# A change to a kernel

A Trainium2 kernel in raw Bass. Each change is traced through the code before it is run; then its result is given, and at the end why.

## The inputs

From the reference program:

~~~python
kernel_name = 'mk_adj_preln_d4_adj_r2_8af697'
~~~

The reference program's inputs, by name, type and shape:

~~~text
x: float32 [128, 64, 384]
adj: float32 [128, 64, 64]
L0_gnn_Wq: float32 [384, 384]
L0_gnn_Wk: float32 [384, 384]
L0_gnn_Wv: float32 [384, 384]
L0_gnn_bv: float32 [384]
L0_gnn_Wo: float32 [384, 384]
L0_gnn_bo: float32 [384]
L1_gnn_W_left: float32 [2, 384, 384]
L1_gnn_W_right: float32 [2, 384, 384]
L1_gnn_W_lin: float32 [2, 384, 384]
L1_gnn_b_lin: float32 [2, 384]
L1_gnn_ln_a: float32 [2, 384]
L1_gnn_ln_b: float32 [2, 384]
L2_gnn_Wl: float32 [2, 384, 384]
L2_gnn_bl: float32 [2, 384]
L2_gnn_Ws: float32 [2, 384, 384]
L2_gnn_bs: float32 [2, 384]
L2_gnn_Wr: float32 [2, 384, 384]
L2_gnn_br: float32 [2, 384]
L2_gnn_ln_w: float32 [2, 384]
L2_gnn_ln_b: float32 [2, 384]
L3_gnn_Wq: float32 [384, 384]
L3_gnn_bq: float32 [384]
L3_gnn_Wk: float32 [384, 384]
L3_gnn_bk: float32 [384]
L3_gnn_Wv: float32 [384, 384]
L3_gnn_bv: float32 [384]
L3_gnn_beta: float32 []
~~~

## The kernel

This version passes the check below. Parts that the changes do not touch are left out, as marked.

~~~python
from contextlib import ExitStack
import concourse.bass as bass
from concourse import mybir
F32 = mybir.dt.float32
F32R = mybir.dt.float32r
ALU = mybir.AluOpType
ACT = mybir.ActivationFunctionType
AX = mybir.AxisListType
P = 128
GRAPHS, NODES, D = 128, 64, 384
KC = D // P
ROWS = GRAPHS * NODES
TILES = 4
# ... lines 14 to 20 left out
BIG = 9.0e15
# ... lines 22 to 31 left out
class Steps:
    def __init__(self, engine, sem, per):
        self.engine, self.sem, self.per, self.n, self.base = engine, sem, per, 0, 0
    def mark(self, instruction):
        instruction.then_inc(self.sem, 1)
        self.n += 1
    def catch_up(self):
        self.engine.wait_ge(self.sem, self.base + self.n)
    def done(self, instruction):
        self.mark(instruction)
        self.catch_up()
    def turn(self, i, before):
        if isinstance(i, int) and i == 0 and before == 0:
            self.base = 0
        else:
            self.base = i * self.per + before
        self.n = 0
    def ended(self):
        assert self.n == self.per, (self.n, self.per)
def attention_phase(nc, ctx, name, shared, x_in, adj_rows, x_out, biases, next_weights):
    proj = name == "l0"
    scale = float(D) ** -0.5 if proj else float(HD) ** -0.5
    w_hi, w_lo, raw, ident = shared["w_hi"], shared["w_lo"], shared["raw"], shared["ident"]
    n_w = 4 if proj else 3
    def sb(n, shape, dt=F32):
        return ctx.enter_context(nc.sbuf_tensor(f"{name}_{n}", shape, dt))
    def sem(n):
        return ctx.enter_context(nc.semaphore(f"{name}_{n}"))
# ... lines 60 to 62 left out
    adj = sb("adj", [P, TILES, NODES])
    bias_qk = adj if proj else sb("score_bias", [P, TILES, NODES])
    masked = None if proj else sb("masked", [P, TILES, NODES])
# ... lines 66 to 68 left out
    kX = sb("kX", [P, KC, 2 * TILES, HPC, NODES])
    s_b = sb("s_b", [P, HEADS, NODES])
    s_d = sb("s_d", [P, 2, HEADS, NODES])
    e_x = sb("e_x", [P, HEADS * NODES])
    eT = sb("eT", [P, PAIRS, P])
    vX = sb("vX", [P, 2, 2, PAIRS, 2, HD + 1])
    o_rows = sb("o_rows", [P, D])
    oT_hi = sb("oT_hi", [P, KC, P], F32R)
    oT_lo = sb("oT_lo", [P, KC, P], F32R)
    bv = sb("bv", [P, D])
# ... lines 79 to 86 stand in the diff
    rstd = sb("rstd", [P, TILES])
    nbias = sb("nbias", [P, TILES])
    mx = sb("mx", [P, 2, HEADS])
    mn = sb("mn", [P, 2, HEADS])
    most = sb("most", [P, HEADS])
    rs = sb("rs", [P, HEADS])
    psT = ctx.enter_context(nc.psum_tensor(f"{name}_psT", [P, 512], F32))
# ... lines 94 to 97 left out
    S_all = psS[:, :, :].rearrange("p a b -> p (a b)")[:, 0:HEADS * NODES]
# ... lines 99 to 105 left out
    adj_in = sem("adj_in")
    xr_in = sem("xr_in")
    xr_set = sem("xr_set")
    bias_set = sem("bias_set")
# ... lines 110 to 121 left out
    s_read = sem("s_read")
# ... lines 123 to 127 left out
    v_set = sem("v_set")
    o_done = sem("o_done")
    o_set = sem("o_set")
    oT_done = sem("oT_done")
    oT_hi_set = sem("oT_hi_set")
    oT_set = sem("oT_set")
    y_done = sem("y_done")
    y_set = sem("y_set")
    stored = sem("stored")
    dve_step = sem("dve_step")
    pool_step = sem("pool_step")
    def rows(ap, i):
        return ap[bass.ds(i * COLS, COLS), :].rearrange("(t p) n -> p t n", p=P)
    last = GROUPS - 1
    block = ctx.enter_context(nc.Block())
    @block.sync
    def _(sp):
        n_consts = 0
        for dst, src in biases(bv, bo, b_q, b_k, beta):
            sp.dma_start(dst, src).then_inc(consts, 16)
            n_consts += 1
        assert n_consts == (2 if proj else 4)
        sp.dma_start(xl[:], rows(x_in, 0)).then_inc(xl_in, 16)
        sp.dma_start(adj[:], rows(adj_rows, 0)).then_inc(adj_in, 16)
        sp.dma_start(xr[:], rows(x_in, 0)).then_inc(xr_in, 16)
        sp.wait_ge(w_lo_set, n_w)
        load_weights(sp, raw, next_weights, shared["w_loaded"])
        def turn(i, ahead):
            if ahead:
                sp.wait_ge(h_set, i * TILES + TILES)
                sp.dma_start(xl[:], rows(x_in, i + 1)).then_inc(xl_in, 16)
            for t in range(TILES):
                if t == 2 and ahead:
                    sp.wait_ge(s_read, i * TILES + TILES)
                    if not proj:
                        sp.wait_ge(bias_set, i + 1)
                    sp.dma_start(adj[:], rows(adj_rows, i + 1)).then_inc(adj_in, 16)
                sp.wait_ge(y_set, i * TILES + t + 1)
                sp.dma_start(x_out[bass.ds(i * COLS + t * P, P), :], xr[:, t, :]).then_inc(stored, 16)
            sp.wait_ge(stored, i * (16 * TILES) + 16 * TILES)
            if ahead:
                sp.dma_start(xr[:], rows(x_in, i + 1)).then_inc(xr_in, 16)
        with sp.Fori(0, last) as i:
            turn(i, True)
        turn(last, False)
    @block.gpsimd
    def _(pool):
        step = Steps(pool, pool_step, 0)
        nc.gpsimd.memset(kX[:], 0.0).then_inc(zeroed, 1)
# ... lines 177 to 195 stand in the diff
        if not proj:
            step.turn(0, 0)
            score_bias(0)
        before = step.n
        def turn(i, ahead):
            step.turn(i, before)
            if proj:
                pool.wait_ge(xr_in, i * 16 + 16)
                nc.gpsimd.tensor_tensor(xr[:], xr[:], bo[:, :].rearrange("p (a n) -> p a n", a=1).broadcast_to([P, TILES, D]),
                                        ALU.add).then_inc(xr_set, 1)
            if ahead:
# ... lines 207 to 213 stand in the diff
        turn(last, False)
    @block.scalar
    def _(act):
        act.wait_ge(shared["w_loaded"], shared["w_count"][name])
        for s in range(n_w):
            nc.scalar.activation(w_hi[:, s], raw[:, s], ACT.Copy).then_inc(w_hi_set, 1)
        act.wait_ge(consts, 32 if proj else 64)
        act.wait_ge(zeroed, 5)
        def normalise(i):
            act.wait_ge(nbias_set, i + 1)
# ... lines 224 to 230 left out
        def keys(i, c):
            act.wait_ge(k_done, i * KC + c + 1)
            for m in range(HPC):
                part = slice(HD * m, HD * (m + 1))
                src = psW[1][part, :].rearrange("p (g n) -> p g n", g=2 * TILES)
                if proj:
# ... lines 237 to 255 left out
        def turn(i, ahead):
            for t in range(TILES):
                if t == TILES - 1 and ahead:
                    normalise(i + 1)
                if proj and t >= 2:
                    oT_parts(i, t - 2)
                if t >= 1:
                    eT_copy(i, t - 1)
                exponentials(i, t)
            if proj:
                oT_parts(i, TILES - 2)
            if ahead:
                hT_parts(i + 1, 0)
            eT_copy(i, TILES - 1)
            if ahead:
                for t in range(1, TILES):
                    hT_parts(i + 1, t)
            if proj:
                oT_parts(i, TILES - 1)
            if ahead:
                for c in range(KC):
                    keys(i + 1, c)
# ... lines 278 to 281 left out
    def _(dve):
        step = Steps(dve, dve_step, 0)
        for s in range(n_w):
            dve.wait_ge(w_hi_set, s + 1)
            nc.vector.tensor_tensor(w_lo[:, s], raw[:, s], w_hi[:, s].bitcast(F32), ALU.subtract)\
              .then_inc(w_lo_set, 1)
        dve.wait_ge(consts, 32 if proj else 64)
        dve.wait_ge(zeroed, 5)
        def statistics(i):
            dve.wait_ge(xl_in, i * 16 + 16)
# ... lines 292 to 297 stand in the diff
            nc.vector.tensor_scalar(var[:], mv[:, :, 1], LN_EPS, None, ALU.add).then_inc(var_set, 1)
        def shifts(i):
            dve.wait_ge(rstd_set, i + 1)
            nc.vector.scalar_tensor_tensor(nbias[:], mv[:, :, 0], -1.0, rstd[:], ALU.mult, ALU.mult)\
              .then_inc(nbias_set, 1)
        def hT_parts(i, t):
            dve.wait_ge(hT_hi_set, i * TILES + t + 1)
            cols = slice(t * P, (t + 1) * P)
            nc.vector.tensor_tensor(hT_lo[:, :, cols], psS[:, t % 2, 0:D].rearrange("p (c n) -> p c n", c=KC),
                                    hT_hi[:, :, cols].bitcast(F32), ALU.subtract).then_inc(hT_set, 1)
        def queries(i, c):
            dve.wait_ge(q_done, i * KC + c + 1)
            if proj:
                nc.vector.tensor_scalar(qT[:, c, :], psW[0][:], scale, None, ALU.mult).then_inc(q_set, 1)
            else:
                nc.vector.tensor_scalar(qT[:, c, :], psW[0][:], b_q[:, c:c + 1], scale, ALU.add, ALU.mult)\
                  .then_inc(q_set, 1)
        def add_bias(i, t):
            if t == 0:
                dve.wait_ge(adj_in, i * 16 + 16)
                if not proj:
                    dve.wait_ge(bias_set, i + 1)
            dve.wait_ge(s_done, i * TILES + t + 1)
            if t >= 1:
                dve.wait_ge(d_set, i * TILES + t)
                if proj:
                    step.catch_up()
            nc.vector.tensor_tensor(s_b[:], S_all.rearrange("p (h n) -> p h n", h=HEADS),
                                    bias_qk[:, t:t + 1, :].broadcast_to([P, HEADS, NODES]), ALU.add)\
              .then_inc(s_read, 1)
            dve.wait_ge(s_read, i * TILES + t + 1)
        def less_maximum(i, t):
            step.done(nc.vector.tensor_reduce(mx[:, t % 2, :], s_b[:], axis=AX.X, op=ALU.max))
            nc.vector.tensor_tensor(s_d[:, t % 2], s_b[:],
                                    mx[:, t % 2, :].rearrange("p (h n) -> p h n", n=1).broadcast_to([P, HEADS, NODES]),
                                    ALU.subtract).then_inc(d_set, 1)
            if proj:
                step.mark(nc.vector.tensor_reduce(mn[:, t % 2, :], s_b[:], axis=AX.X, op=ALU.min))
        def values(i, t):
            dve.wait_ge(v_done, i * TILES + t + 1)
            for g in range(2):
                for b in range(2):
                    part = slice(NODES * b, NODES * (b + 1))
                    src = psW[0][NODES * g:NODES * (g + 1), 0:D].rearrange("p (a b d) -> p a b d", b=2, d=HD)[:, :, b, :]
                    bias = bv[part, :].rearrange("p (a b d) -> p a b d", b=2, d=HD)[:, :, b, :]
                    ins = nc.vector.tensor_tensor(vX[part, t % 2, g, :, b, 0:HD], src, bias, ALU.add)
            ins.then_inc(v_set, 1)
        def row_output(i, t):
            dve.wait_ge(o_done, i * TILES + t + 1)
            if proj:
                nc.vector.scalar_tensor_tensor(most[:], mn[:, t % 2, :], -1.0, mx[:, t % 2, :], ALU.mult, ALU.max)
            step.done(nc.vector.reciprocal(rs[:], O_all[:, :, HD]))
            if proj:
                step.done(nc.vector.scalar_tensor_tensor(rs[:], most[:], 0.0, rs[:], ALU.not_equal, ALU.mult))
            ins = nc.vector.tensor_tensor(o_rows[:, :].rearrange("p (h d) -> p h d", h=HEADS), O_all[:, :, 0:HD],
                                          rs[:, :].rearrange("p (h n) -> p h n", n=1).broadcast_to([P, HEADS, HD]),
                                          ALU.mult)
            ins.then_inc(o_set, 1)
            if not proj:
# ... lines 357 to 359 left out
                nc.vector.tensor_tensor(xr[:, t, :], xr[:, t, :], o_rows[:], ALU.add).then_inc(y_set, 1)
# ... lines 361 to 364 left out
        def result(i, t):
            if t == 0:
                dve.wait_ge(xr_set, i + 1)
            dve.wait_ge(y_done, i * TILES + t + 1)
            nc.vector.tensor_tensor(xr[:, t, :], psW[1][:, 0:D], xr[:, t, :], ALU.add).then_inc(y_set, 1)
        statistics(0)
        shifts(0)
        for t in range(TILES):
            hT_parts(0, t)
        for c in range(KC):
            queries(0, c)
        before = step.n
        step.per = 2 + TILES * (4 if proj else 2)
        def turn(i, ahead):
            step.turn(i, before)
            for t in range(TILES):
                add_bias(i, t)
                if proj and t >= 2:
                    oT_parts(i, t - 2)
                less_maximum(i, t)
                values(i, t)
                if proj and t >= 2:
                    result(i, t - 2)
                if t >= 1:
                    row_output(i, t - 1)
                if t == 1 and ahead:
                    statistics(i + 1)
                if t == 2 and ahead:
                    shifts(i + 1)
            if proj:
                oT_parts(i, TILES - 2)
            if ahead:
                hT_parts(i + 1, 0)
            if proj:
                result(i, TILES - 2)
            if ahead:
                hT_parts(i + 1, 1)
            row_output(i, TILES - 1)
            if ahead:
                hT_parts(i + 1, 2)
                hT_parts(i + 1, 3)
            if proj:
                oT_parts(i, TILES - 1)
            if ahead:
                queries(i + 1, 0)
            if proj:
                result(i, TILES - 1)
            if ahead:
                queries(i + 1, 1)
                queries(i + 1, 2)
        with dve.Fori(0, last) as i:
            turn(i, True)
            step.ended()
        turn(last, False)
    @block.tensor
    def _(pe):
# ... lines 421 to 441 left out
        def scores(i, t):
# ... lines 443 to 446 left out
            else:
                pe.wait_ge(s_read, i * TILES + t)
            for c in range(KC):
                for g in range(2):
                    lo = t * P + g * NODES
                    ins = nc.tensor.matmul(S_all[NODES * g:NODES * (g + 1), c * HPC * NODES:(c + 1) * HPC * NODES],
                                           qT[:, c, lo:lo + NODES], kX[:, c, 2 * t + g].rearrange("p h n -> p (h n)"),
# ... lines 454 to 464 left out
        def weigh(i, t):
            pe.wait_ge(eT_set, i * TILES + t + 1)
            pe.wait_ge(v_set, i * TILES + t + 1)
            if not proj and t >= 1:
                pe.wait_ge(o_set, i * TILES + t)
            for a in range(PAIRS):
                for g in range(2):
                    ins = nc.tensor.matmul(psO[NODES * g:NODES * (g + 1), a * 2 * (HD + 1):(a + 1) * 2 * (HD + 1)],
                                           eT[:, a, NODES * g:NODES * (g + 1)],
# ... lines 474 to 480 left out
        def project(i, t, behind_keys=False):
# ... lines 482 to 484 left out
            elif t >= 1:
# ... lines 486 to 495 left out
        def turn(i, ahead):
            for t in range(TILES):
                scores(i, t)
                if proj:
# ... lines 500 to 512 left out
            if ahead:
                pe.wait_ge(s_read, i * TILES + TILES)
            if proj:
# ... lines 516 to 519 left out
            if proj:
# ... lines 521 to 527 left out
            if proj:
                out_transposes(i, TILES - 1)
            if ahead:
# ... lines 531 to 534 left out
                if proj:
                    pe.wait_ge(y_set, i * TILES + TILES - 1)
                keys(i + 1, 0)
            if proj:
                project(i, TILES - 1, behind_keys=ahead)
            if ahead:
                for c in range(1, KC):
                    queries(i + 1, c)
                    if proj and c == 1:
# ... lines 544 to 548 left out
def bilinear_phase(nc, ctx, shared, x_in, adj, x_out, a, next_weights):
# ... lines 550 to 552 left out
    def sb(n, shape, dt=F32):
        return ctx.enter_context(nc.sbuf_tensor(f"l1_{n}", shape, dt))
    def ps(n):
        return ctx.enter_context(nc.psum_tensor(f"l1_{n}", [P, 512], F32))
    def sem(n):
        return ctx.enter_context(nc.semaphore(f"l1_{n}"))
# ... lines 559 to 567 left out
    tri = sb("tri", [P, 2, P])
    u_parts = sb("u_parts", [P, 2, P])
    u_sum = sb("u_sum", [P, P])
    e_u = sb("e_u", [P, P])
    dT = sb("dT", [P, 2, P])
    lin = sb("lin", [P, 2, D + 1])
    act_rows = sb("act_rows", [P, 2, D])
# ... lines 575 to 580 stand in the diff
    nbias = sb("nbias", [P, TILES])
    c_sum, c_r, c_var, c_root, c_inv, c_scale, c_nb = (sb(n, [P, TILES]) for n in (
        "c_sum", "c_r", "c_var", "c_root", "c_inv", "c_scale", "c_nb"))
    c_stats = sb("c_stats", [P, TILES, 6])
    c_mv = sb("c_mv", [P, TILES, 2])
    psU, psX = ps("psU"), ps("psX")
    psW, psC, psT = ([ps(f"{n}{b}") for b in range(2)] for n in ("psW", "psC", "psT"))
# ... lines 588 to 592 left out
    adj_in = sem("adj_in")
# ... lines 594 to 614 left out
    c_var_set = sem("c_var_set")
# ... lines 616 to 622 left out
    pool_step = sem("pool_step")
# ... lines 624 to 629 left out
    def _(sp):
        for dst, name in ((b_lin, "L1_gnn_b_lin"), (ln_a, "L1_gnn_ln_a"), (ln_b, "L1_gnn_ln_b")):
            sp.dma_start(dst[:], a[name].partition_broadcast(P)).then_inc(consts, 16)
        def load_adj(q):
            graphs = adj[bass.ds(q * 2 * TILES, 2 * TILES), :, :].rearrange("(t g) i j -> g i t j", g=2)
            for g in range(2):
                sp.dma_start(adj_bd[NODES * g:NODES * (g + 1), :, NODES * g:NODES * (g + 1)], graphs[g])\
                  .then_inc(adj_in, 16)
# ... lines 638 to 650 left out
        def turn(i, ahead):
            sp.wait_ge(masks_set, 2 * (2 * i + 1))
            sp.wait_ge(adjT_done, 2 * i + 1)
            load_adj(2 * i + 1)
            if ahead:
                sp.wait_ge(h_set, (2 * i + 2) * TILES)
                sp.dma_start(xl[:], rows(x_in, 2 * i + 2)).then_inc(xl_in, 16)
                sp.wait_ge(masks_set, 2 * (2 * i + 2))
                sp.wait_ge(adjT_done, 2 * i + 2)
                load_adj(2 * i + 2)
                sp.wait_ge(h_set, (2 * i + 3) * TILES)
                sp.dma_start(xl[:], rows(x_in, 2 * i + 3)).then_inc(xl_in, 16)
            store(i, 2)
            sp.dma_start(xr[:], rows(x_in, 2 * i + 1)).then_inc(xr_in, 16)
            store(i, 3)
            if ahead:
                sp.dma_start(xr[:], rows(x_in, 2 * i + 2)).then_inc(xr_in, 16)
# ... lines 668 to 671 left out
    def _(pool):
        step = Steps(pool, pool_step, 4 * TILES)
# ... lines 674 to 679 left out
        nc.gpsimd.affine_select(out=tri[:, 0, :], in_=tri[:, 0, :], compare_op=ALU.is_ge, fill=0.0, base=0,
                                pattern=[[-1, P]], channel_multiplier=1).then_inc(zeroed, 1)
        nc.gpsimd.affine_select(out=tri[:, 1, :], in_=tri[:, 1, :], compare_op=ALU.is_gt, fill=0.0, base=0,
# ... lines 683 to 685 left out
        def roots(q):
            pool.wait_ge(var_set, q + 1)
            nc.gpsimd.tensor_tensor(rstd[:], var[:], half[:, 0:1].broadcast_to([P, TILES]), ALU.pow).then_inc(rstd_set, 1)
        def make_masks(q, g):
            pool.wait_ge(adjT_set, q + 1)
            nc.gpsimd.tensor_tensor(masks[g][:, :, 0, :], adjT[g][:], tri[:, 0:1, :].broadcast_to([P, TILES, P]),
                                    ALU.mult).then_inc(masks_set, 1)
            nc.gpsimd.tensor_tensor(masks[g][:, :, 1, :], adj_bd[:], tri[:, 1:2, :].broadcast_to([P, TILES, P]),
                                    ALU.mult).then_inc(masks_set, 1)
        def root(i, k, t):
            pool.wait_ge(c_var_set, (4 * i + k) * TILES + t + 1)
            nc.gpsimd.tensor_tensor(c_root[:, t:t + 1], c_var[:, t:t + 1], half[:, 1:2], ALU.pow).then_inc(c_root_set, 1)
        def affine(i, k, t):
            pool.wait_ge(rows_set, (4 * i + k) * TILES + t + 1)
            row = act_rows[:, t % 2, :]
            step.done(nc.gpsimd.tensor_tensor(row, row, ln_a[:, k // 2, :], ALU.mult))
            nc.gpsimd.tensor_tensor(row, row, ln_b[:, k // 2, :], ALU.add).then_inc(affine_set, 1)
# ... lines 703 to 720 left out
        def turn(i, ahead):
            step.turn(i, 0)
            for k in range(4):
                unit(i, k, ahead)
        with pool.Fori(0, last) as i:
            turn(i, True)
            step.ended()
        turn(last, False)
    @block.scalar
    def _(act):
# ... lines 731 to 748 left out
        def norm_rows(i, k, t):
            act.wait_ge(c_ln_set, (4 * i + k) * TILES + t + 1)
            nc.scalar.activation(act_rows[:, t % 2, :], psC[t % 2][:, 0:D], ACT.Identity, bias=c_nb[:, t:t + 1],
                                 scale=c_scale[:, t:t + 1]).then_inc(rows_set, 1)
# ... lines 753 to 755 left out
        def products(i, k, tail):
            def left(f, t):
                if tail:
                    f(*tail, t)
            def left_T(t):
                if tail and tail[1] < 2:
                    hT_part(2 * TILES + (4 * tail[0] + tail[1]) * TILES + t, tail[1] + 2, t)
            m_part(i, k, 0)
            left(norm_rows, 2)
            m_part(i, k, 1)
            left_T(1)
            m_part(i, k, 2)
            left(norm_rows, 3)
            left_T(2)
            m_part(i, k, 3)
            m_part(i, k, 4)
            left_T(3)
            m_part(i, k, 5)
        def unit(i, k, ahead):
# ... lines 775 to 786 left out
            if k < 3:
                products(i, k + 1, (i, k))
                if ahead and k in (1, 2):
                    normalise(2 * i + k + 1)
            elif ahead:
                products(i + 1, 0, (i, 3))
# ... lines 793 to 800 left out
        products(0, 0, None)
        def turn(i, ahead):
            for k in range(4):
                unit(i, k, ahead)
# ... lines 805 to 808 left out
    def _(dve):
        step = Steps(dve, dve_step, 0)
        for s in range(n_w):
            dve.wait_ge(w_hi_set, s + 1)
            nc.vector.tensor_tensor(w_lo[:, s], raw[:, s], w_hi[:, s].bitcast(F32), ALU.subtract).then_inc(w_lo_set, 1)
        dve.wait_ge(consts, 48)
        dve.wait_ge(zeroed, 7)
        def statistics(q):
            dve.wait_ge(xl_in, q * 16 + 16)
# ... lines 818 to 823 stand in the diff
            nc.vector.tensor_scalar(var[:], mv[:, :, 1], LN_EPS, None, ALU.add).then_inc(var_set, 1)
        def shifts(q):
            dve.wait_ge(rstd_set, q + 1)
            nc.vector.scalar_tensor_tensor(nbias[:], mv[:, :, 0], -1.0, rstd[:], ALU.mult, ALU.mult)\
              .then_inc(nbias_set, 1)
        def hT_part(index, k, t):
            dve.wait_ge(hT_hi_set, index + 1)
# ... lines 831 to 837 left out
        def mask_u(i, k, t):
# ... lines 839 to 841 left out
            step.done(nc.vector.tensor_tensor(u_parts[:], psU[:, 0:2 * P].rearrange("p (s n) -> p s n", s=2),
                                              masks[k % 2][:, t], ALU.mult))
            nc.vector.tensor_tensor(u_sum[:], u_parts[:, 0, :], u_parts[:, 1, :], ALU.add).then_inc(u_set, 1)
        def lin_copy(i, k, t):
            dve.wait_ge(lin_done, (4 * i + k) * TILES + t + 1)
            nc.vector.tensor_tensor(lin[:, t % 2, 0:D], psW[t % 2][:, 0:D], b_lin[:, k // 2, :], ALU.add)\
              .then_inc(lin_set, 1)
        def weigh_adj(i, k, t):
            dve.wait_ge(e_set, (4 * i + k) * TILES + t + 1)
            nc.vector.tensor_tensor(dT[:, t % 2, :], e_u[:], adjT[k % 2][:, t, :], ALU.mult).then_inc(d_set, 1)
        def context_statistics(i, k, t):
            dve.wait_ge(c_done, (4 * i + k) * TILES + t + 1)
            one = slice(t, t + 1)
            step.mark(nc.vector.tensor_scalar(c_sum[:, one], psC[t % 2][:, D:D + 1], 1e-10, None, ALU.add))
            step.done(nc.vector.bn_stats(c_stats[:, t, :], psC[t % 2][:, 0:D]))
            step.mark(nc.vector.reciprocal(c_r[:, one], c_sum[:, one]))
            step.done(nc.vector.bn_aggr(c_mv[:, t, :], c_stats[:, t, :]))
            nc.vector.tensor_scalar(c_var[:, one], c_mv[:, t, 1:2], c_r[:, one], c_r[:, one], ALU.mult, ALU.mult)\
              .then_inc(c_var_set, 1)
        def context_norm(i, k, t):
            dve.wait_ge(c_root_set, (4 * i + k) * TILES + t + 1)
            one = slice(t, t + 1)
            step.done(nc.vector.tensor_scalar(c_inv[:, one], c_root[:, one], var_scale ** 0.5, eps, ALU.mult, ALU.add))
            step.done(nc.vector.reciprocal(c_inv[:, one], c_inv[:, one]))
            step.done(nc.vector.tensor_tensor(c_scale[:, one], c_inv[:, one], c_r[:, one], ALU.mult))
            nc.vector.scalar_tensor_tensor(c_nb[:, one], c_mv[:, t, 0:1], -1.0, c_scale[:, one], ALU.mult, ALU.mult)\
              .then_inc(c_ln_set, 1)
        def result(i, k, t):
# ... lines 870 to 872 left out
            nc.vector.scalar_tensor_tensor(xr[:, t, :], act_rows[:, t % 2, :], 0.0, xr[:, t, :], ALU.max, ALU.add)\
              .then_inc(y_set, 1)
        def products(i, k, tail, q):
            def left(f, t):
                if tail:
                    f(*tail, t)
            def left_end(t):
                if tail and tail[1] < 2:
                    hT_part(2 * TILES + (4 * tail[0] + tail[1]) * TILES + t, tail[1] + 2, t)
                elif tail:
                    result(*tail, t)
            m_part(i, k, 0)
            left(context_norm, 2)
            left(context_statistics, 3)
            m_part(i, k, 1)
            left_end(1)
            m_part(i, k, 2)
            left(context_norm, 3)
            left_end(2)
            m_part(i, k, 3)
            m_part(i, k, 4)
            left_end(3)
            if q is not None:
                statistics(q)
            m_part(i, k, 5)
            if q is not None:
                shifts(q)
        def unit(i, k, ahead):
# ... lines 901 to 914 left out
            if k < 3:
                products(i, k + 1, (i, k), 2 * i + k + 1 if ahead and k in (1, 2) else None)
            elif ahead:
                products(i + 1, 0, (i, 3), None)
# ... lines 919 to 930 left out
        products(0, 0, None, None)
        before = step.n
        step.per = 4 * TILES * 8 + 2 * 2
        def turn(i, ahead):
            step.turn(i, before)
            for k in range(4):
                unit(i, k, ahead)
        with dve.Fori(0, last) as i:
            turn(i, True)
            step.ended()
        turn(last, False)
    @block.tensor
    def _(pe):
# ... lines 944 to 954 left out
        def first_transposes(q, index, t):
            pe.wait_ge(h_set, q * TILES + t + 1)
            if not isinstance(index, int) or index >= 2:
# ... lines 958 to 964 left out
        def adj_transposes(q):
            pe.wait_ge(adj_in, 32 * (q + 1))
            if not (isinstance(q, int) and q == 0):
# ... lines 968 to 999 left out
        def products(i, k, tail):
            def left_T(t):
                if tail and tail[1] < 2:
                    next_transposes(*tail, t)
            if tail:
                pe.wait_ge(lin_set, (4 * tail[0] + tail[1] + 1) * TILES)
            product(i, k, 0)
            if tail:
                context(*tail, 3)
            product(i, k, 1)
            left_T(1)
            product(i, k, 2)
            left_T(2)
            product(i, k, 3)
            product(i, k, 4)
            left_T(3)
            product(i, k, 5)
            if tail:
                pe.wait_ge(rows_set, (4 * tail[0] + tail[1] + 1) * TILES)
        def unit(i, k, ahead):
# ... lines 1020 to 1032 left out
            if k < 3:
                products(i, k + 1, (i, k))
            elif ahead:
                products(i + 1, 0, (i, 3))
# ... lines 1037 to 1044 left out
        products(0, 0, None)
        def turn(i, ahead):
            for k in range(4):
                unit(i, k, ahead)
# ... lines 1049 to 1051 left out
def directed_phase(nc, ctx, shared, x_in, adj, x_out, a, next_weights):
# ... lines 1053 to 1055 left out
    def sb(n, shape, dt=F32):
        return ctx.enter_context(nc.sbuf_tensor(f"l2_{n}", shape, dt))
    def ps(n):
        return ctx.enter_context(nc.psum_tensor(f"l2_{n}", [P, 512], F32))
    def sem(n):
        return ctx.enter_context(nc.semaphore(f"l2_{n}"))
# ... lines 1062 to 1065 left out
    adj_rows = [sb(f"adj{g}", [P, TILES, NODES]) for g in range(2)]
    mx = sb("mx", [P, TILES])
    s_u = sb("s_u", [P, TILES, NODES])
    e_u = sb("e_u", [P, TILES, NODES])
    delta = sb("delta", [P, TILES, NODES])
    delta_diag = sb("delta_diag", [P, TILES, NODES])
# ... lines 1072 to 1074 left out
    r = sb("r", [P, 2, TILES])
    tri = sb("tri", [P, 2, P])
    eye = sb("eye", [P, NODES])
    dT = sb("dT", [P, TILES, 2, P])
    sides = sb("sides", [P, 2, 2, D])
    selves = sb("selves", [P, 2, D])
    con = sb("con", [P, TILES, D])
# ... lines 1082 to 1092 stand in the diff
    psW = [ps(f"psW{b}") for b in range(3)]
    psT = [ps(f"psT{b}") for b in range(2)]
    w_hi_set = sem("w_hi_set")
    w_lo_set = sem("w_lo_set")
    zeroed = sem("zeroed")
    consts = sem("consts")
    xl_in = sem("xl_in")
    adj_in = [sem(f"adj_in{g}") for g in range(2)]
# ... lines 1101 to 1123 left out
    c_var_set = sem("c_var_set")
# ... lines 1125 to 1130 left out
    pool_step = sem("pool_step")
# ... lines 1132 to 1145 left out
    def _(sp):
# ... lines 1147 to 1149 left out
        adj_flat = adj.rearrange("b q k -> (b q) k")
        sp.dma_start(xl[:], rows(x_in, 0)).then_inc(xl_in, 16)
        for g in range(2):
            sp.dma_start(adj_rows[g][:], rows(adj_flat, g)).then_inc(adj_in[g], 16)
# ... lines 1154 to 1165 left out
        def turn(i, ahead):
            if ahead:
                sp.wait_ge(h_set, (2 * i + 2) * TILES)
                sp.dma_start(xl[:], rows(x_in, 2 * i + 2)).then_inc(xl_in, 16)
                for g in range(2):
                    sp.wait_ge(delta_set, 4 * i + 3 + g)
                    sp.wait_ge(s_set, 4 * i + 3 + g)
                    sp.dma_start(adj_rows[g][:], rows(adj_flat, 2 * i + 2 + g)).then_inc(adj_in[g], 16)
                sp.wait_ge(h_set, (2 * i + 3) * TILES)
                sp.dma_start(xl[:], rows(x_in, 2 * i + 3)).then_inc(xl_in, 16)
            store(i, 0, ahead)
            store(i, 1, ahead)
# ... lines 1178 to 1181 left out
    def _(pool):
        step = Steps(pool, pool_step, 4 * TILES)
# ... lines 1184 to 1187 left out
        nc.gpsimd.tensor_tensor(eye[:], ident[:, 0:NODES], ident[:, NODES:P], ALU.add).then_inc(zeroed, 1)
        pool.wait_ge(zeroed, 4)
        for s, sign in enumerate((1, -1)):
            nc.gpsimd.affine_select(out=tri[:, s, :], in_=tri[:, s, :], compare_op=ALU.is_gt, fill=0.0, base=0,
# ... lines 1192 to 1194 left out
        def roots(q):
            pool.wait_ge(var_set, q + 1)
            nc.gpsimd.tensor_tensor(rstd[:], var[:], half[:].broadcast_to([P, TILES]), ALU.pow).then_inc(rstd_set, 1)
        def diagonal(i, k):
            pool.wait_ge(delta_set, 4 * i + k + 1)
            nc.gpsimd.tensor_tensor(delta_diag[:], delta[:], eye[:].rearrange("p (t n) -> p t n", t=1)
                                    .broadcast_to([P, TILES, NODES]), ALU.mult).then_inc(diag_set, 1)
        def root(i, k, t):
            pool.wait_ge(c_var_set, (4 * i + k) * TILES + t + 1)
            nc.gpsimd.tensor_tensor(c_root[:, t:t + 1], c_var[:, t:t + 1], half[:], ALU.pow).then_inc(c_root_set, 1)
        def affine(i, k, t):
            pool.wait_ge(norm_set, (4 * i + k) * TILES + t + 1)
            step.done(nc.gpsimd.tensor_tensor(con[:, t, :], con[:, t, :], ln_w[:, k // 2, :], ALU.mult))
            nc.gpsimd.tensor_tensor(con[:, t, :], con[:, t, :], ln_b[:, k // 2, :], ALU.add).then_inc(affine_set, 1)
# ... lines 1209 to 1211 left out
        def turn(i, ahead):
            step.turn(i, 0)
            for k in range(4):
                if k >= 2 and ahead:
                    roots(2 * i + k)
                root(i, k, 0)
                affine(i, k, 0)
                root(i, k, 1)
                affine(i, k, 1)
                root(i, k, 2)
                if k < 3:
                    diagonal(i, k + 1)
                elif ahead:
                    diagonal(i + 1, 0)
                root(i, k, 3)
                affine(i, k, 2)
                affine(i, k, 3)
        with pool.Fori(0, last) as i:
            turn(i, True)
            step.ended()
        turn(last, False)
    @block.scalar
    def _(act):
# ... lines 1235 to 1250 left out
        def block_diagonal(i, k):
            act.wait_ge(delta_set, 4 * i + k + 1)
            for g in range(2):
                part = slice(NODES * g, NODES * (g + 1))
                nc.scalar.activation(delta_bd[part, :, part], delta[part], ACT.Copy).then_inc(bd_set, 1)
        def norm_rows(i, k, t):
            act.wait_ge(c_ln_set, (4 * i + k) * TILES + t + 1)
            nc.scalar.activation(con[:, t, :], con[:, t, :], ACT.Identity, bias=c_nb[:, t:t + 1],
                                 scale=c_scale[:, t:t + 1]).then_inc(norm_set, 1)
# ... lines 1260 to 1280 left out
        def turn(i, ahead):
            for k in range(4):
                for t in range(TILES):
                    slot(i, k, t, ahead)
# ... lines 1285 to 1288 left out
    def _(dve):
        step = Steps(dve, dve_step, 0)
        for s in range(n_w):
            dve.wait_ge(w_hi_set, s + 1)
            nc.vector.tensor_tensor(w_lo[:, s], raw[:, s], w_hi[:, s].bitcast(F32), ALU.subtract).then_inc(w_lo_set, 1)
        dve.wait_ge(consts, 80)
        dve.wait_ge(zeroed, 6)
        def statistics(q):
            dve.wait_ge(xl_in, q * 16 + 16)
# ... lines 1298 to 1303 stand in the diff
            nc.vector.tensor_scalar(var[:], mv[:, :, 1], LN_EPS, None, ALU.add).then_inc(var_set, 1)
        def shifts(q):
            dve.wait_ge(rstd_set, q + 1)
            nc.vector.scalar_tensor_tensor(nbias[:], mv[:, :, 0], -1.0, rstd[:], ALU.mult, ALU.mult)\
              .then_inc(nbias_set, 1)
        def hT_part(index, unit, t):
            dve.wait_ge(hT_hi_set, index + 1)
# ... lines 1311 to 1313 left out
        def less_maximum(i, k):
            dve.wait_ge(u_done, 4 * i + k + 1)
            u = psU[:].rearrange("p (t n) -> p t n", t=TILES)
            for g in range(2):
                part = slice(NODES * g, NODES * (g + 1))
                step.mark(nc.vector.tensor_reduce(mx[part, :], u[part, :, part], axis=AX.X, op=ALU.max))
            step.catch_up()
            for g in range(2):
                part = slice(NODES * g, NODES * (g + 1))
                most = mx[part, :].rearrange("p (t n) -> p t n", n=1).broadcast_to([NODES, TILES, NODES])
                ins = nc.vector.tensor_tensor(s_u[part], u[part, :, part], most, ALU.subtract)
            ins.then_inc(s_set, 1)
        def row_factors(i, k):
            dve.wait_ge(e_set, 4 * i + k + 1)
            dve.wait_ge(adj_in[k % 2], (i + 1) * 16)
            nc.vector.tensor_tensor(delta[:], e_u[:], adj_rows[k % 2][:], ALU.mult).then_inc(delta_set, 1)
            step.mark(nc.vector.tensor_reduce(z_sum[:], e_u[:], axis=AX.X, op=ALU.add))
            dve.wait_ge(delta_set, 4 * i + k + 1)
            step.done(nc.vector.tensor_reduce(d_sum[:], delta[:], axis=AX.X, op=ALU.add))
            step.done(nc.vector.scalar_tensor_tensor(r[:, k % 2, :], z_sum[:], 1e-10, d_sum[:], ALU.mult, ALU.add))
            step.mark(nc.vector.reciprocal(r[:, k % 2, :], r[:, k % 2, :]))
            dve.wait_ge(diag_set, 4 * i + k + 1)
            step.done(nc.vector.tensor_reduce(own[:, k % 2, :], delta_diag[:], axis=AX.X, op=ALU.add))
        def attention_parts(i, k):
            dve.wait_ge(dT_done, 4 * i + k + 1)
            whole = psE[:].rearrange("p (t s n) -> p t s n", t=TILES, s=1).broadcast_to([P, TILES, 2, P])
            side = tri[:].rearrange("p (t s) n -> p t s n", t=1).broadcast_to([P, TILES, 2, P])
            nc.vector.tensor_tensor(dT[:], whole, side, ALU.mult).then_inc(dT_set, 1)
        def side_copy(i, k, t, s):
            n = (4 * i + k) * TILES + t
            dve.wait_ge(side_done, 2 * n + s + 1)
            nc.vector.tensor_tensor(sides[:, t % 2, s, :], psW[s][:, 0:D], (b_l, b_r)[s][:, k // 2, :], ALU.add)\
              .then_inc(side_set, 1)
        def self_copy(i, k, t):
            dve.wait_ge(self_done, (4 * i + k) * TILES + t + 1)
            nc.vector.tensor_tensor(selves[:, t % 2, :], psW[2][:, 0:D], b_s[:, k // 2, :], ALU.add).then_inc(self_set, 1)
        def context(i, k, t):
            n = (4 * i + k) * TILES + t
            one = slice(t, t + 1)
            dve.wait_ge(c_done, n + 1)
            dve.wait_ge(self_set, n + 1)
            nc.vector.scalar_tensor_tensor(con[:, t, :], selves[:, t % 2, :], own[:, k % 2, one], psC[:, 0:D],
# ... lines 1356 to 1365 stand in the diff
            step.done(nc.vector.tensor_tensor(c_scale[:, one], c_root[:, one], r[:, k % 2, one], ALU.mult))
            nc.vector.scalar_tensor_tensor(c_nb[:, one], c_mv[:, t, 0:1], -1.0, c_scale[:, one], ALU.mult, ALU.mult)\
              .then_inc(c_ln_set, 1)
        def result(i, k, t):
            g = k - 2
            if t == 0:
                dve.wait_ge(xr_in[g], (i + 1) * 16)
            dve.wait_ge(affine_set, (4 * i + k) * TILES + t + 1)
            nc.vector.scalar_tensor_tensor(xr[g][:, t, :], con[:, t, :], 0.0, xr[g][:, t, :], ALU.max, ALU.add)\
# ... lines 1375 to 1409 left out
                    result(i, 3, x)
        for q in range(2):
            statistics(q)
            shifts(q)
            for t in range(TILES):
                hT_part(q * TILES + t, q, t)
# ... lines 1416 to 1422 stand in the diff
                for t in range(TILES):
                    slot(i, k, t, ahead)
        with dve.Fori(0, last) as i:
            turn(i, True)
            step.ended()
        turn(last, False)
    @block.tensor
    def _(pe):
# ... lines 1431 to 1436 left out
        def transposes(index, src, t):
            if not (isinstance(index, int) and index < 2):
# ... lines 1439 to 1442 left out
        def products(i, k):
            pe.wait_ge(hT_set, (4 * i + (0, 2, 3, 4)[k]) * TILES + (1 if k == 0 else 0) * TILES)
            if not (isinstance(i, int) and i == 0 and k == 0):
                pe.wait_ge(s_set, 4 * i + k)
            for t in range(TILES):
                ins = split_matmul(nc, psU[:, t * P:(t + 1) * P], h_cols(k, t), h_cols(k, t))
            ins.then_inc(u_done, 1)
# ... lines 1450 to 1474 left out
        def slot(i, k, t, ahead):
            side(i, k, t, 0)
            side(i, k, t, 1)
            if t == 0:
                delta_transposes(i, k)
            self_part(i, k, t)
# ... lines 1481 to 1487 stand in the diff
                if source < 2:
                    pe.wait_ge(affine_set, (4 * i + source) * TILES + x + 1)
                    transposes(T_index(i, source, x), con[:, x, :], x)
# ... lines 1491 to 1498 stand in the diff
        for q in range(2):
            for t in range(TILES):
                pe.wait_ge(h_set, q * TILES + t + 1)
                transposes(q * TILES + t, h[:, t, :], t)
        products(0, 0)
        pe.wait_ge(w_lo_set, n_w)
        def turn(i, ahead):
            for k in range(4):
                for t in range(TILES):
                    slot(i, k, t, ahead)
# ... lines 1509 to 1518 left out
def build(nc, a, out, phases=PHASES):
    x = a["x"].rearrange("b n d -> (b n) d")
    adj_rows = a["adj"].rearrange("b q k -> (b q) k")
    out_rows = out.rearrange("b n d -> (b n) d")
    graph_phase = {"l1": bilinear_phase, "l2": directed_phase}
    with ExitStack() as ctx:
# ... lines 1525 to 1538 left out
        with nc.Block() as block:
# ... lines 1540 to 1543 left out
            def _(pool):
# ... lines 1545 to 1547 left out
                nc.gpsimd.affine_select(out=ident[:], in_=ident[:], compare_op=ALU.not_equal, fill=1.0, base=0,
# ... lines 1549 to 1552 left out
        for k, name in enumerate(phases):
# ... lines 1554 to 1556 left out
            with ExitStack() as phase:
                if name == "l0":
                    def biases(bv, bo, b_q, b_k, beta):
                        return [(bv[:], across(a["L0_gnn_bv"])), (bo[:], across(a["L0_gnn_bo"]))]
                    attention_phase(nc, phase, name, shared, source, adj_rows, target, biases, following)
                elif name == "l3":
                    def biases(bv, bo, b_q, b_k, beta):
                        return [(bv[:], across(a["L3_gnn_bv"])), (b_q[:], a["L3_gnn_bq"]), (b_k[:], a["L3_gnn_bk"]),
                                (beta[:], a["L3_gnn_beta"].partition_broadcast(P))]
                    attention_phase(nc, phase, name, shared, source, adj_rows, target, biases, following)
                else:
                    graph_phase[name](nc, phase, shared, source, a["adj"], target, a, following)
            source = target
def laid_out(inputs):
    import numpy as np
    arrays = {}
    for n, v in inputs.items():
# ... lines 1574 to 1576 left out
        elif n in ("L3_gnn_bq", "L3_gnn_bk"):
            arrays[n] = np.ascontiguousarray(v.reshape(KC, P).T)
        elif n in ("L0_gnn_Wq", "L0_gnn_Wk", "L0_gnn_Wv", "L0_gnn_Wo"):
            arrays[n] = np.ascontiguousarray(v.T)
        elif n in ("L1_gnn_W_left", "L1_gnn_W_right", "L1_gnn_W_lin", "L2_gnn_Wl", "L2_gnn_Wr", "L2_gnn_Ws"):
# ... lines 1582 to 1586 left out
def kernel(**inputs):
# ... lines 1588 to 1593 left out
    out = nc.dram_tensor("out_x", (GRAPHS, NODES, D), F32, kind="ExternalOutput").ap()
# ... lines 1595 to 1597 left out
~~~

## The check

Each version is built for the chip and then run in the instruction-level simulator with its race detector on. The run must end, and the outputs must be finite and agree with the reference within bounds. A version can fail by a data race, a semaphore race, a deadlock, NaN or inf, wrong values, a read of memory that it has not written, or a refusal by the build. The simulator fills memory that was never written with NaN and refuses most reads of bytes that still belong to an earlier tile.

## Change 1, to the kernel above

~~~diff
--- before.py
+++ after.py
@@ -79,8 +79,9 @@
     bo = sb("bo", [P, D])
     b_q = sb("b_q", [P, KC])
     b_k = sb("b_k", [P, KC])
-    beta = sb("beta", [P, 1])
+    beta, zero, least = (sb(n, [P, 1]) for n in ("beta", "zero", "least"))
     stats = sb("stats", [P, TILES, 6])
+    pause = sb("pause", [P, 1])
     mv = sb("mv", [P, TILES, 2])
     var = sb("var", [P, TILES])
     half = sb("half", [P, TILES])
@@ -177,19 +178,23 @@
         nc.gpsimd.memset(vX[:], 0.0).then_inc(zeroed, 1)
         nc.gpsimd.memset(half[:], -0.5).then_inc(zeroed, 1)
         pool.wait_ge(zeroed, 3)
+        nc.gpsimd.memset(zero[:], 0.0)
+        nc.gpsimd.memset(least[:], -BIG)
         for b in range(2):
             nc.gpsimd.memset(vX[NODES * b:NODES * (b + 1), :, :, :, b, HD:HD + 1], 1.0).then_inc(zeroed, 1)
         def roots(i):
             pool.wait_ge(var_set, i + 1)
             nc.gpsimd.tensor_tensor(rstd[:], var[:], half[:], ALU.pow).then_inc(rstd_set, 1)
+        def constant(x):
+            return x[:, :].rearrange("p (t n) -> p t n", t=1).broadcast_to([P, TILES, NODES])
         def score_bias(i):
             pool.wait_ge(adj_in, i * 16 + 16)
-            nc.gpsimd.tensor_scalar(masked[:], adj[:], 0.0, -BIG, ALU.is_le, ALU.mult).then_inc(pool_step, 1)
+            step.done(nc.gpsimd.tensor_tensor(masked[:], adj[:], constant(zero), ALU.is_le))
+            step.mark(nc.gpsimd.tensor_tensor(masked[:], masked[:], constant(least), ALU.mult))
             if not (isinstance(i, int) and i == 0):
                 pool.wait_ge(s_read, i * TILES)
-            nc.gpsimd.tensor_scalar(bias_qk[:], adj[:], beta[:], None, ALU.mult).then_inc(pool_step, 1)
-            step.n += 2
-            pool.wait_ge(pool_step, step.base + step.n)
+            step.mark(nc.gpsimd.tensor_tensor(bias_qk[:], adj[:], constant(beta), ALU.mult))
+            step.catch_up()
             nc.gpsimd.tensor_tensor(bias_qk[:], bias_qk[:], masked[:], ALU.add).then_inc(bias_set, 1)
         pool.wait_ge(consts, 32 if proj else 64)
         roots(0)
@@ -207,7 +212,7 @@
                 roots(i + 1)
                 if not proj:
                     score_bias(i + 1)
-        step.per = 0 if proj else 2
+        step.per = 0 if proj else 3
         with pool.Fori(0, last) as i:
             turn(i, True)
             step.ended()
@@ -292,6 +297,7 @@
             for t in range(TILES):
                 ins = nc.vector.bn_stats(stats[:, t, :], xl[:, t, :])
             step.done(ins)
+            nc.vector.memset(pause[:], 0.0)
             for t in range(TILES):
                 ins = nc.vector.bn_aggr(mv[:, t, :], stats[:, t, :])
             step.done(ins)
@@ -575,6 +581,7 @@
     b_lin, ln_a, ln_b = (sb(n, [P, 2, D]) for n in ("b_lin", "ln_a", "ln_b"))
     half = sb("half", [P, 2])
     stats = sb("stats", [P, TILES, 6])
+    pause = sb("pause", [P, 1])
     mv = sb("mv", [P, TILES, 2])
     var = sb("var", [P, TILES])
     rstd = sb("rstd", [P, TILES])
@@ -818,6 +825,7 @@
             for t in range(TILES):
                 ins = nc.vector.bn_stats(stats[:, t, :], xl[:, t, :])
             step.done(ins)
+            nc.vector.memset(pause[:], 0.0)
             for t in range(TILES):
                 ins = nc.vector.bn_aggr(mv[:, t, :], stats[:, t, :])
             step.done(ins)
@@ -1082,11 +1090,12 @@
     b_l, b_r, b_s, ln_w, ln_b = (sb(n, [P, 2, D]) for n in ("b_l", "b_r", "b_s", "ln_w", "ln_b"))
     half = sb("half", [P, 1])
     stats = sb("stats", [P, TILES, 6])
+    pause = sb("pause", [P, 1])
     mv = sb("mv", [P, TILES, 2])
     var = sb("var", [P, TILES])
     rstd = sb("rstd", [P, TILES])
     nbias = sb("nbias", [P, TILES])
-    c_var, c_root, c_scale, c_nb = (sb(n, [P, TILES]) for n in ("c_var", "c_root", "c_scale", "c_nb"))
+    c_r2, c_var, c_root, c_scale, c_nb = (sb(n, [P, TILES]) for n in ("c_r2", "c_var", "c_root", "c_scale", "c_nb"))
     c_stats = sb("c_stats", [P, TILES, 6])
     c_mv = sb("c_mv", [P, TILES, 2])
     psU, psE, psC = ps("psU"), ps("psE"), ps("psC")
@@ -1298,6 +1307,7 @@
             for t in range(TILES):
                 ins = nc.vector.bn_stats(stats[:, t, :], xl[:, t, :])
             step.done(ins)
+            nc.vector.memset(pause[:], 0.0)
             for t in range(TILES):
                 ins = nc.vector.bn_aggr(mv[:, t, :], stats[:, t, :])
             step.done(ins)
@@ -1356,10 +1366,10 @@
                                            ALU.mult, ALU.add).then_inc(c_set, 1)
             dve.wait_ge(c_set, n + 1)
             step.done(nc.vector.bn_stats(c_stats[:, t, :], con[:, t, :]))
+            nc.vector.tensor_tensor(c_r2[:, one], r[:, k % 2, one], r[:, k % 2, one], ALU.mult)
             step.done(nc.vector.bn_aggr(c_mv[:, t, :], c_stats[:, t, :]))
-            step.done(nc.vector.tensor_scalar(c_var[:, one], c_mv[:, t, 1:2], r[:, k % 2, one], r[:, k % 2, one],
-                                              ALU.mult, ALU.mult))
-            nc.vector.tensor_scalar(c_var[:, one], c_var[:, one], 1e-12, None, ALU.add).then_inc(c_var_set, 1)
+            nc.vector.tensor_scalar(c_var[:, one], c_mv[:, t, 1:2], c_r2[:, one], 1e-12, ALU.mult, ALU.add)\
+              .then_inc(c_var_set, 1)
         def context_norm(i, k, t):
             one = slice(t, t + 1)
             dve.wait_ge(c_root_set, (4 * i + k) * TILES + t + 1)
@@ -1416,7 +1426,7 @@
         less_maximum(0, 0)
         row_factors(0, 0)
         before = step.n
-        step.per = 4 * (2 + 5 + TILES * (3 + 1)) + 2 * 2
+        step.per = 4 * (2 + 5 + TILES * (2 + 1)) + 2 * 2
         def turn(i, ahead):
             step.turn(i, before)
             for k in range(4):
@@ -1481,7 +1491,7 @@
             if t == 3 and k < 3:
                 products(i, k + 1)
             elif t == 3 and ahead:
-                pass
+                products(i + 1, 0)
             if t >= 1:
                 context(i, k, t - 1)
             for source, x in jobs(k, t, ahead):
@@ -1491,8 +1501,6 @@
                 else:
                     pe.wait_ge(h_set, (2 * i + source) * TILES + x + 1)
                     transposes(T_index(i, source, x), h[:, x, :], x)
-            if t == 3 and k == 3 and ahead:
-                products(i + 1, 0)
             if t == 3:
                 context(i, k, 3)
                 pe.wait_ge(self_set, (4 * i + k + 1) * TILES)
~~~

### Trace

**1. Hunks.**
- Attention allocations: `zero`, `least` and `pause`, each `[P, 1]`; `beta` keeps its name.
- Attention Pool: two memsets without an increment. `score_bias` becomes three counted `tensor_tensor` calls plus the final add, touching `masked`, `adj`, `bias_qk`, `pool_step`.
- `step.per` on Pool goes from 2 to 3 when not `proj`.
- Three `statistics` bodies gain `nc.vector.memset(pause[:], 0.0)`; two more `pause` allocations.
- Directed phase: new `c_r2 [P, TILES]`; `context` forms r squared, then one `tensor_scalar` into `c_var`. `step.per` term 3+1 becomes 2+1.
- Directed PE: `products(i + 1, 0)` moves ahead of `context(i, k, t - 1)` and the jobs of slot (3, 3).

**2. Do `zero` and `least` land before their first read?** The only reads are in `score_bias`, through `constant(zero)` and `constant(least)`, and neither memset carries a semaphore. After them Pool issues two `vX` memsets, bringing `zeroed` from 3 to 5. DVE does `dve.wait_ge(zeroed, 5)` before `statistics(0)`, which ends in `var_set`. Pool's `roots(0)` does `pool.wait_ge(var_set, i + 1)` before `score_bias(0)`.
The chain is therefore least memset, `vX` memsets complete, DVE, `var_set`, Pool. The Trainium skill's GPSIMD page says that consecutive Pool instructions are no barrier between cores, but that each core takes the next instruction after its own share and that completion needs all eight cores, idle ones sending a dummy. Completion of the later `vX` memset thus covers the earlier share of every core. Both reads are also partition-local. The line that closes it is `pool.wait_ge(var_set, i + 1)`.

**3. Operand forms of `score_bias`.** `x[:, :]` is `[P, 1]`, rearranged to `[P, 1, 1]` and broadcast to `[P, 4, 64]`, matching `masked` and `adj`. All operands are SBUF fp32, so Pool is not near PSUM. `beta` arrives by DMA; Pool waits `consts` at 64 (four DMAs) first. Values: `is_le` gives 1 or 0, times -9e15 gives -9e15 or -0, the same as the former `is_le, mult` pair. The Trainium skill does not list the ALU ops of a Pool `tensor_tensor`. The kernel already uses `pow` and `mult` there, and `is_le` stood in the Pool `tensor_scalar`. A small refusal risk remains.

**4. Pool counts.** First call: `step.turn(0, 0)`, base 0. `step.done(is_le)` waits for 1. The two marks bring n to 3, `catch_up` waits for 3, then the add is issued. `before` is 3.
Loop trip i = 0: base 0*3+3 = 3, waits 4 then 6, n = 3, so `ended()` holds. Trip i = 5: base 18, waits 19 and 21. The final turn has `ahead` false and uses none. For `proj`, per and before are 0 as before.

**5. Reuse of `masked`, `adj` and `bias_qk`.** Could the next `is_le` overwrite `masked` while the previous add reads it? Pool first waits `adj_in`, whose DMA SP issues only after `sp.wait_ge(bias_set, i + 1)`, which is incremented by that add. The same wait protects `adj`, since the add follows `catch_up`. `bias_qk` is overwritten only after `pool.wait_ge(s_read, i * TILES)`, the full count of the previous turn's four reads. The in-place multiply of `masked` follows the wait inside `step.done`. No gap is left.

**6. `pause`.** Nobody reads it. Each memset is on DVE between `step.done(bn_stats)` and the `bn_aggr` loop, which ends in another `step.done`. Successive writes to `pause` therefore have counted DVE waits between them, and the memset itself does not alter n. `sb` exists in all three phases under separate prefixes, so names do not collide. It touches neither `stats` nor `mv`.

**7. `c_r2`.** Sequence: `bn_stats` done, unmarked multiply into `c_r2[:, one]`, `bn_aggr` done, then `tensor_scalar` reading `c_mv` and `c_r2`. Is `c_r2` ready when read? `bn_aggr` follows the multiply on DVE, which the Trainium skill describes as strict FIFO, flushing its pipe after each op. Waiting for `bn_aggr` covers the earlier multiply. That page also warns that a direct same-engine read-after-write is stale without a semaphore or one op between; here both stand between.
`r` was completed in `row_factors`: its reciprocal is marked, and the following `step.done` on `own` waits for the full count. Pool reads `c_var` only after `c_var_set`, which is now on its sole write. Value: var*r² + 1e-12, the former value up to rounding. A pointer scalar followed by an immediate is the form already used in `queries`.

**8. DVE count in the directed phase.** Per unit: `less_maximum` marks 2; `row_factors` marks `z_sum`, `d_sum`, `r`, reciprocal and `own`, 5. Per tile: `bn_stats` and `bn_aggr`, 2, plus `c_scale`, 1. Two statistics calls add 2 each. Total 4*(7+12)+4 = 80, agreeing with the new `step.per`.

**9. The moved `products(i + 1, 0)`.** It waits `hT_set` at (4(i+1))*4+4 = 16i+20 and `s_set` at 4i+4. For i = 0 that is 20 and 4. Eight hT parts come from the prologue, four each from sources 0 and 1, so 20 needs all four source 2 parts, if indices follow source order.
Does any source 2 transpose stand in the jobs of slot (3, 3), now behind this wait? If so, PE would wait on itself for ever. `jobs` and the body of DVE `slot` are left out.
Printed constraints: `2 * i + source` uses the current i, and the next turn's `products(i+1, 1)` needs 24, so source 3 also has to be transposed, seemingly within turn i after source 2. This suggests source 2 ends before slot (3, 3), but does not prove it.

**10. The same move against `context`.** PE now waits for `hT_set` before `context(i, 3, 2)`. If DVE awaited that context's `c_done` before producing the last source 2 part, a cycle would close. For k < 3 the same order already works: `products(i, 3)` in slot (2, 3) precedes `context(i, 2, 2)` while needing source 1's last part. For k = 3 the hidden DVE slot order decides.
The `s_set` 4i+4 comes from `less_maximum(i, 3)`, whose `u_done` was posted by slot (2, 3), so that wait has no new dependence.

**11. PSUM at the new place.** `psU` is rewritten only after `s_set` 4i+4, covering its last DVE reader. The contexts use `psC`, and the transposes presumably `psT`, on the same engine. Reading the hT columns of unit 0 earlier shortens the distance to no later writer. No race arises from the move.

**12. Weighing.** Counts, reuse and operand shapes all close. The riskiest new access is `zero`/`least`, closed by the `var_set` wait behind `zeroed` at 5. The one open place is the moved `products(i + 1, 0)`, whose failure would be a deadlock; the order of sources implied by the indices makes this less likely than not. The forecast is a pass.

Verdict before the run: it passes the check (chance of passing: 71 in 100).

### Result

The version was refused by the build.

~~~text
AssertionError: tensor_tensor on nc.gpsimd: is_le with in0 dt.float32, in1 dt.float32 and out dt.float32 has no Pool-engine datapath: with a floating-point out the Pool engine runs only pow, or add, subtract and mult on floating-point inputs (neuron-cc: NCC_IBIR766 "the Pool engine only supports pow/add/subtract/mult for float TensorTensor", or NCC_IXCG966 / NCC_IXCG083 when in0 is a 32- or 64-bit integer); use nc.vector.tensor_tensor
  line 1574, in build: attention_phase(nc, phase, name, shared, source, adj_rows, target, biases, following)
  line 174, in attention_phase: @block.gpsimd
  line 203, in _: score_bias(0)
  line 192, in score_bias: step.done(nc.gpsimd.tensor_tensor(masked[:], adj[:], constant(zero), ALU.is_le))
~~~

## Trying a fix

The message refuses `is_le` in a float32 `tensor_tensor` on `nc.gpsimd`: with a floating-point output only pow, add, subtract and mult run there. It comes from `score_bias(0)` in the attention phase, whose first line now reads `nc.gpsimd.tensor_tensor(masked[:], adj[:], constant(zero), ALU.is_le)`. That line of the change sets it off. Step 3 named a refusal risk but left it open. Before the change the same comparison stood in a Pool `tensor_scalar`, which passed. The repair must compare `adj` with 0.0 on Pool, write 1 or 0 to `masked`, and be counted once, so that `step.per` stays 3. A one-operation `tensor_scalar` does this; moving the comparison to DVE would need new waits. The other printed Pool `tensor_tensor` calls use only pow, mult or add. `zero` loses its reader and goes.

~~~diff
--- before.py
+++ after.py
@@ -80,5 +80,5 @@
     b_q = sb("b_q", [P, KC])
     b_k = sb("b_k", [P, KC])
-    beta, zero, least = (sb(n, [P, 1]) for n in ("beta", "zero", "least"))
+    beta, least = (sb(n, [P, 1]) for n in ("beta", "least"))
     stats = sb("stats", [P, TILES, 6])
     pause = sb("pause", [P, 1])
@@ -179,5 +179,4 @@
         nc.gpsimd.memset(half[:], -0.5).then_inc(zeroed, 1)
         pool.wait_ge(zeroed, 3)
-        nc.gpsimd.memset(zero[:], 0.0)
         nc.gpsimd.memset(least[:], -BIG)
         for b in range(2):
@@ -190,5 +189,5 @@
         def score_bias(i):
             pool.wait_ge(adj_in, i * 16 + 16)
-            step.done(nc.gpsimd.tensor_tensor(masked[:], adj[:], constant(zero), ALU.is_le))
+            step.done(nc.gpsimd.tensor_scalar(masked[:], adj[:], 0.0, None, ALU.is_le))
             step.mark(nc.gpsimd.tensor_tensor(masked[:], masked[:], constant(least), ALU.mult))
             if not (isinstance(i, int) and i == 0):
~~~

The comparison returns to the instruction form that the build took before, with an immediate and no second operation, a shape that the `beta` line also had. Counts stay at 3 per call, and the multiply by `least` and by `beta` are allowed operations. The refusal may have hidden a later fault: the moved `products(i + 1, 0)` could wait for `hT_set` before the transposes it needs, and the order in `jobs` is not printed. A pass is somewhat more likely. Chance of passing: 66 in 100.

The patched version failed with a data race.

~~~text
RaceCondition: Serialization hazard (Pool instruction with Q7 core 4 writing SBUF partitions 64-79 then Pool instruction with Q7 core 0 writing SBUF partitions 64-79): the earlier instruction is Pool instruction #11 and engine Pool is only synchronized with Pool instructions through #10 when the current instruction issues; two Q7 cores both reading, or both writing, the same 16 SBUF partitions at the same time can corrupt data and hang the Pool engine (seen on trn2 hardware). Make the Pool engine wait for the earlier instruction's completion before it issues the current one.
Earlier instruction:
I-177 :  PL Memset wait:S[l0_zeroed]>=3 out=[dt.float32@l0_least_set:[[1, 128], [1, 1]]] mode=Const constant=3657419678 
Current instruction:
I-179 :  PL Memset out=[dt.float32@l0_vX_set+101441:[[1584, 64], [66, 24]]] mode=Const constant=1065353216  update:S[l0_zeroed]++1
~~~

### A second try, on top of the first

The build's refusal is gone, so the first cause and its patch held; a race that the refusal hid now shows. Pool instruction #11 is the memset of `l0_least`, 128 partitions from partition 0, where Q7 core 4 writes 64-79. The current one is the `vX` memset with b = 1: 64 partitions from 64, with cores counted from there, so core 0 writes 64-79. The `least` memset stands after `pool.wait_ge(zeroed, 3)` with no increment, and Pool is synchronized only through #10. The change's line `nc.gpsimd.memset(least[:], -BIG)`, by its place, sets it off. Its completion must be awaited before the `vX` loop without altering the totals of 5 that ACT and DVE await. Placed before the `half` memset, it is covered by the existing wait for 3.

~~~diff
--- before.py
+++ after.py
@@ -177,7 +177,7 @@
         nc.gpsimd.memset(kX[:], 0.0).then_inc(zeroed, 1)
         nc.gpsimd.memset(vX[:], 0.0).then_inc(zeroed, 1)
+        nc.gpsimd.memset(least[:], -BIG)
         nc.gpsimd.memset(half[:], -0.5).then_inc(zeroed, 1)
         pool.wait_ge(zeroed, 3)
-        nc.gpsimd.memset(least[:], -BIG)
         for b in range(2):
             nc.gpsimd.memset(vX[NODES * b:NODES * (b + 1), :, :, :, b, HD:HD + 1], 1.0).then_inc(zeroed, 1)
~~~

Each core serves the `least` memset before its share of `half`, so the third increment of `zeroed` covers both, and the `vX` loop starts behind it. The memsets before the wait all start at partition 0, giving each core its own partitions. No count changes. The remaining risk is a further hidden fault, chiefly a deadlock at the moved `products(i + 1, 0)`, whose surrounding job order is not printed; a pass stays somewhat more likely. Chance of passing: 66 in 100.

The patched version passed the check.

The run confirms both patches together; the patched version was not run on a chip. The fault is cured, and no wait was added. The patch gives up `zero` and the Pool `tensor_tensor` form of the comparison only; the moved `products(i + 1, 0)` stays and did not deadlock. The first try's "a shape that the `beta` line also had" is wrong for the immediate: that line took the pointer scalar `beta[:]`. The comparison is also not the first line of `score_bias`, as that try says; it follows `pool.wait_ge(adj_in, i * 16 + 16)`.

## Why change 1 failed

The rule that decides the refusal comes from the message: on Pool a floating-point `tensor_tensor` admits pow, add, subtract and mult, and no comparison. Before the change, the comparison was protected by its form: it stood in a `tensor_scalar`, which this refusal does not concern.

The second fault has a rule of its own. A Pool instruction counts its Q7 cores from the start partition of its operand, so a full memset and one that starts at `NODES` give the same 16 partitions to different cores. Issue order does not hold one core back for another; a wait on the earlier instruction's completion does, as the Trainium skill's GPSIMD page also warns for reads of another core's writes. Before the change `pool.wait_ge(zeroed, 3)` stood directly in front of the `vX` loop and covered all that preceded it.

On a chip. The build refuses this version, so no program exists and nothing reaches a chip.

The trace in hindsight. Step 3 reached the right place and then relied on "`is_le` stood in the Pool `tensor_scalar`" to leave only "a small refusal risk". That assumed that an op admitted in one instruction form is admitted in another. The printed Pool `tensor_tensor` calls that passed use only `pow`, `mult` and `add`, and the change altered exactly the form of the comparison. This was a strong warning, though the rule itself comes from the message.

Step 2 asked only whether `zero` and `least` land before their reads. It did not compare the unawaited memsets with the `vX` memset behind them, whose operand starts at another partition and so moves the cores; the race lay there. Step 12 called this access the riskiest but took it as closed. Its "The one open place" also dropped the refusal risk that step 3 had left.

Step 12 named the moved `products(i + 1, 0)` as the one open place. The patched version keeps that move and passed, so the feared deadlock is not there.

To carry over. When a change turns a Pool `tensor_scalar` into a `tensor_tensor`, check each ALU op against what the new form admits for its dtypes: with a floating-point output the message allows only pow, or add, subtract and mult on floating-point inputs. When it adds a Pool compute instruction without a wait, compare its operands' start partitions with those of the Pool instructions before and after it from which no completion wait separates it.
